# First version of a two-phase raw Bass kernel for cross-attention and a mixture-of-experts FFN, with software-pipelined engine loops and hand-placed semaphores

A Trainium2 kernel in raw Bass, reviewed for correctness before it was run.

## The reference

~~~python
import numpy as np
import jax
import jax.numpy as jnp
def _softmax(x, axis=-1):
    return jax.nn.softmax(x, axis=axis)
def _gelu(x):
    return jax.nn.gelu(x, approximate=True)
def _silu(x):
    return jax.nn.silu(x)
def _sigmoid(x):
    return jax.nn.sigmoid(x)
def _layernorm(x, axis=-1, eps=1e-05):
    m = jnp.mean(x, axis=axis, keepdims=True)
    v = jnp.var(x, axis=axis, keepdims=True)
    return (x - m) / jnp.sqrt(v + eps)
def _scatter_add(tgt, idx, src, axis=0):
    return tgt.at[idx].add(src)
def _segment_sum(src, seg, n):
    return jax.ops.segment_sum(src, seg, n)
kernel_name = 'mk_xattn_ffn_d1_seqx_r4_cf1e5e'
def setup_inputs(seed: int=0):
    np.random.seed(seed)
    _w = jnp.asarray
    def _rec_inputs():
        import jax
        import jax.numpy as jnp
        _rk = jax.random.key(seed)
        x = -0.0002928 + 1 * jax.random.normal(jax.random.fold_in(_rk, 1), (16, 512, 256), jnp.float32)
        _lenS = 512 - jax.random.randint(jax.random.fold_in(_rk, 7), (16,), 0, max(1, 512 // 4) + 1, jnp.int32)
        _lenS2 = 64 - jax.random.randint(jax.random.fold_in(_rk, 8), (16,), 0, max(1, 64 // 4) + 1, jnp.int32)
        _ctx_1024P = jax.random.normal(jax.random.fold_in(_rk, 11), (16, 16, 256), jnp.float32)
        _ctx_1024c = jax.random.dirichlet(jax.random.fold_in(_rk, 511), 0.3 * jnp.ones((16,), jnp.float32), (16, 64))
        _ctx_1024t = jnp.einsum('bsk,bkd->bsd', _ctx_1024c, _ctx_1024P)
        _ctx_1024t = _ctx_1024t * jax.lax.rsqrt(jnp.mean(jnp.square(_ctx_1024t)) + 1e-12) * 0.953939
        ctx_1024 = -1.39393e-06 + 0.999914 * (_ctx_1024t + 0.3 * jax.random.normal(jax.random.fold_in(_rk, 611), (16, 64, 256), jnp.float32))
        return (x, ctx_1024)
    x, ctx_1024 = _rec_inputs()
    def _L0_xattn_setup():
        import jax, jax.numpy as jnp
        import numpy as np
        B, N, D_MODEL, H, DH = (2, 512, 256, 16, 64)
        SCALE = DH ** (-0.5)
        key = jax.random.key(seed)
        ks = jax.random.split(key, 6)
        def lin(k, fan_in, shape):
            return jax.random.normal(k, shape, dtype=jnp.float32) / np.sqrt(fan_in)
        return {'x': jax.random.normal(ks[0], (B, N, D_MODEL), dtype=jnp.float32), 'context': jax.random.normal(ks[1], (B, N, D_MODEL), dtype=jnp.float32), 'Wq': lin(ks[2], D_MODEL, (D_MODEL, H * DH)), 'Wk': lin(ks[3], D_MODEL, (D_MODEL, H * DH)), 'Wv': lin(ks[4], D_MODEL, (D_MODEL, H * DH)), 'Wo': lin(ks[5], H * DH, (H * DH, D_MODEL)), 'bo': jnp.zeros((D_MODEL,), dtype=jnp.float32)}
    _L0_xattn_all = _L0_xattn_setup()
    _L0_xattn_in = {k: v for k, v in _L0_xattn_all.items() if k in ('Wq', 'Wk', 'Wv', 'Wo', 'bo')}
    del _L0_xattn_all
    def _L0_ffn_setup():
        import jax, jax.numpy as jnp
        import numpy as np
        from jax import lax
        DIM = 256
        INTER = 128
        N_EXPERTS = 16
        TOPK = 4
        ROUTE_SCALE = 2.5
        VOCAB = 8000
        def _silu_and_mul(gu):
            gate, up = jnp.split(gu, 2, axis=-1)
            return jax.nn.silu(gate) * up
        key = jax.random.key(seed)
        ks = jax.random.split(key, 8)
        x = jax.random.normal(ks[0], (2, 128, DIM), dtype=jnp.float32)
        input_ids = jax.random.randint(ks[1], (2, 128), 0, VOCAB)
        s = 0.02
        gate_w = jax.random.normal(ks[2], (N_EXPERTS, DIM), dtype=jnp.float32) * s
        gate_b = jax.random.normal(ks[3], (N_EXPERTS,), dtype=jnp.float32) * s
        w13 = jax.random.normal(ks[4], (N_EXPERTS, 2 * INTER, DIM), dtype=jnp.float32) * s
        w2 = jax.random.normal(ks[5], (N_EXPERTS, DIM, INTER), dtype=jnp.float32) * s
        w13_s = jax.random.normal(ks[6], (2 * INTER, DIM), dtype=jnp.float32) * s
        w2_s = jax.random.normal(ks[7], (DIM, INTER), dtype=jnp.float32) * s
        return {'x': x, 'input_ids': input_ids, 'gate_w': gate_w, 'gate_b': gate_b, 'w13': w13, 'w2': w2, 'w13_s': w13_s, 'w2_s': w2_s}
    _L0_ffn_all = _L0_ffn_setup()
    _L0_ffn_in = {k: v for k, v in _L0_ffn_all.items() if k in ('input_ids', 'gate_w', 'gate_b', 'w13', 'w2', 'w13_s', 'w2_s')}
    del _L0_ffn_all
    return {'x': x, 'ctx_1024': ctx_1024, 'L0_xattn_Wq': _L0_xattn_in['Wq'], 'L0_xattn_Wk': _L0_xattn_in['Wk'], 'L0_xattn_Wv': _L0_xattn_in['Wv'], 'L0_xattn_Wo': _L0_xattn_in['Wo'], 'L0_xattn_bo': _L0_xattn_in['bo'], 'L0_ffn_input_ids': _L0_ffn_in['input_ids'], 'L0_ffn_gate_w': _L0_ffn_in['gate_w'], 'L0_ffn_gate_b': _L0_ffn_in['gate_b'], 'L0_ffn_w13': _L0_ffn_in['w13'], 'L0_ffn_w2': _L0_ffn_in['w2'], 'L0_ffn_w13_s': _L0_ffn_in['w13_s'], 'L0_ffn_w2_s': _L0_ffn_in['w2_s']}
def reference(x, ctx_1024, L0_xattn_Wq, L0_xattn_Wk, L0_xattn_Wv, L0_xattn_Wo, L0_xattn_bo, L0_ffn_input_ids, L0_ffn_gate_w, L0_ffn_gate_b, L0_ffn_w13, L0_ffn_w2, L0_ffn_w13_s, L0_ffn_w2_s):
    import jax
    import jax.numpy as jnp
    def _L0_xattn_ref(x, context, Wq, Wk, Wv, Wo, bo):
        import jax, jax.numpy as jnp
        import numpy as np
        B, N, D_MODEL, H, DH = (2, 512, 256, 16, 64)
        SCALE = DH ** (-0.5)
        b, n, _ = x.shape
        m = context.shape[1]
        q = (x @ Wq).reshape(b, n, H, DH)
        k = (context @ Wk * SCALE).reshape(b, m, H, DH)
        v = (context @ Wv).reshape(b, m, H, DH)
        scores = jnp.einsum('bihd,bjhd->bhij', q, k)
        attn = jax.nn.softmax(scores, axis=-1)
        out = jnp.einsum('bhij,bjhd->bihd', attn, v)
        out = out.reshape(b, n, H * DH)
        return out @ Wo + bo
    def _L0_ffn_ref(x, input_ids, gate_w, gate_b, w13, w2, w13_s, w2_s):
        import jax, jax.numpy as jnp
        import numpy as np
        from jax import lax
        DIM = 256
        INTER = 128
        N_EXPERTS = 16
        TOPK = 4
        ROUTE_SCALE = 2.5
        VOCAB = 8000
        def _silu_and_mul(gu):
            gate, up = jnp.split(gu, 2, axis=-1)
            return jax.nn.silu(gate) * up
        B, S, D = x.shape
        xt = x.reshape(-1, D)
        T = xt.shape[0]
        scores = jax.nn.sigmoid(xt.astype(jnp.float32) @ gate_w.T)
        biased = scores + gate_b
        _, idx = lax.top_k(biased, TOPK)
        w = jnp.take_along_axis(scores, idx, axis=-1)
        w = w / jnp.sum(w, axis=-1, keepdims=True)
        w = w * ROUTE_SCALE
        comb = jnp.zeros((T, N_EXPERTS), jnp.float32)
        comb = comb.at[jnp.arange(T)[:, None], idx].add(w)
        comb = comb.astype(x.dtype)
        def expert_body(y, args):
            w13_e, w2_e, c_e = args
            h = _silu_and_mul(xt @ w13_e.T)
            return (y + c_e[:, None] * (h @ w2_e.T), None)
        y, _ = lax.scan(expert_body, jnp.zeros_like(xt), (w13, w2, comb.T))
        y = y + _silu_and_mul(xt @ w13_s.T) @ w2_s.T
        return y.astype(x.dtype).reshape(B, S, D)
    x = x + _L0_xattn_ref(_layernorm(x, axis=-1), ctx_1024, L0_xattn_Wq, L0_xattn_Wk, L0_xattn_Wv, L0_xattn_Wo, L0_xattn_bo)
    x = x + _L0_ffn_ref(_layernorm(x, axis=-1), L0_ffn_input_ids, L0_ffn_gate_w, L0_ffn_gate_b, L0_ffn_w13, L0_ffn_w2, L0_ffn_w13_s, L0_ffn_w2_s)
    return x
_drawn_inputs = setup_inputs
def setup_inputs(seed=0):
    import zlib
    import numpy as np
    out = dict(_drawn_inputs(seed))
    spreads = {'L0_xattn_bo': (0.0, 0.1)}
    factors = {'L0_ffn_gate_w': 5.138,
     'L0_ffn_gate_b': 8.0,
     'L0_ffn_w13': 4.356,
     'L0_ffn_w2': 4.349,
     'L0_ffn_w13_s': 5.461,
     'L0_ffn_w2_s': 5.46}
    for name, (base, spread) in spreads.items():
        noise = np.random.default_rng([zlib.crc32(name.encode()), seed]).standard_normal(out[name].shape)
        drawn = base * np.exp(spread * noise) if base else spread * noise
        out[name] = jnp.asarray(drawn.astype(out[name].dtype))
    for name, factor in factors.items():
        out[name] = (out[name] * factor).astype(out[name].dtype)
    return out
~~~

## The kernel

A first version; none has passed the check yet.

Phase A folds Wq into the keys and Wo into the values per batch, so that scores are one matmul chain per half and attention output is one matmul chain per token tile. It then normalises, routes, and writes the residual, the transposed activations and the expert weights to scratch. All small PE jobs share two PSUM banks in strict alternation, and job numbers worked out in Python give every wait value on `side_full` and `side_read`. Phase B runs all sixteen experts and the shared one with split high and low F32R operands, pipelined over up-projection, transpose and down-projection.

~~~python
from contextlib import ExitStack
import concourse.bass as bass
from concourse import mybir
F32 = mybir.dt.float32
F32R = mybir.dt.float32r
ALU = mybir.AluOpType
ACT = mybir.ActivationFunctionType
AX = mybir.AxisListType
P = 128
B, N, D = 16, 512, 256
H, DH = 16, 64
C = 64
KD = D // P
PAIRS = H // 2
HC = H * C
TILES = B * N // P
TPB = N // P
E, I, TOPK = 16, 128, 4
EA = E + 1
SCALE = DH ** -0.5
ROUTE_SCALE = 2.5
EPS = 1e-5
BODY = 2 * TPB
TURNS = TILES // BODY
BASE_E = 2.718281828459045
NEVER = 3.0e38
def build(nc, x, ctxT, wq, wk, wv, wo, bo, gateT, gate_b, w13, w2, w13_s, w2_s, out):
    x_t = x.rearrange("b (t p) d -> (b t) p d", p=P)
    out_t = out.rearrange("b (t p) d -> (b t) p d", p=P)
    scratch = {
        "k": nc.dram_tensor("keys_scratch", [B, P, PAIRS, C], F32).ap(),
        "v": nc.dram_tensor("values_scratch", [B, P, PAIRS, C], F32).ap(),
        "x1": nc.dram_tensor("x1_scratch", [TILES, P, D], F32).ap(),
        "xn2T": nc.dram_tensor("xn2T_scratch", [TILES, P, KD, P], F32).ap(),
        "comb": nc.dram_tensor("comb_scratch", [TILES, P, E], F32).ap(),
    }
    with ExitStack() as outer:
        ident = outer.enter_context(nc.sbuf_tensor("ident", [P, P], F32))
        with ExitStack() as ctx:
            phase_a(nc, ctx, x_t, ctxT, wq, wk, wv, wo, bo, gateT, gate_b, ident, scratch)
        with ExitStack() as ctx:
            phase_b(nc, ctx, w13, w2, w13_s, w2_s, ident, scratch, out_t)
def turns(eng, body, count, drain, step):
    for u in range(body):
        step(0, u)
    with eng.Fori(1, count - 1) as i:
        for u in range(body):
            step(i, u)
    for u in range(body):
        step(count - 1, u)
    for u in range(drain):
        step(count, u)
QUARTER = [["T0", "T1", "U0"], ["G0", "G1", "U1"], ["G2", "G3", "U2"], ["U3"]]
PREP_ORDER = ["T0", "T1", "G0", "G1", "G2", "G3", "U0", "U1", "U2", "U3"]
OWN = [("O", 0), ("XT", 1), ("RT", 2)]
def side_jobs(m):
    prep = QUARTER[m % TPB] if m + TPB - m % TPB < TILES else []
    return list(prep) + [name for name, lag in OWN if 0 <= m - lag < TILES]
def jobs_before(m):
    return len(PREP_ORDER) + sum(len(side_jobs(w)) for w in range(m))
PER_TURN = jobs_before(3 * BODY) - jobs_before(2 * BODY)
class Job:
    def __init__(self, turn, at):
        self.count, self.before, self.bank = turn * PER_TURN + (at + 1), turn * (PER_TURN // 2) + at // 2, at % 2
        self.first = isinstance(turn, int) and turn == 0 and at < 2
def side_job(i, u, name):
    if isinstance(i, int):
        m = i * BODY + u
        return Job(0, jobs_before(m) + side_jobs(m).index(name))
    m = 2 * BODY + u
    return Job(i, jobs_before(m) + side_jobs(m).index(name) - 2 * PER_TURN)
def prep_job(i, u, name):
    if isinstance(i, int) and i * BODY + u < TPB:
        return Job(0, PREP_ORDER.index(name))
    quarter = [name in q for q in QUARTER].index(True)
    return side_job(i, u // TPB * TPB - TPB + quarter, name)
def valid(i, u, d):
    return 0 <= i * BODY + u + d < TILES if isinstance(i, int) else True
def prepares(i, u):
    return not isinstance(i, int) or i * BODY + u + TPB - u % TPB < TILES
def after_first(i, u):
    return not isinstance(i, int) or i * BODY + u >= 1
def phase_a(nc, ctx, x_t, ctxT, wq, wk, wv, wo, bo, gateT, gate_b, ident, scratch):
    k_d, v_d, x1_d, xn2T_d, comb_d = (scratch[k] for k in ("k", "v", "x1", "xn2T", "comb"))
    def sb(name, shape, dt=F32):
        return ctx.enter_context(nc.sbuf_tensor(name, shape, dt))
    def sem(name):
        return ctx.enter_context(nc.semaphore(name))
    bo_b = sb("bo_b", [P, D])
    gb_b = sb("gb_b", [P, TPB, E])
    gate = sb("gate", [P, KD, E])
    base_e = sb("base_e", [P, E])
    minus_half = sb("minus_half", [P, 2])
    wqT = sb("wqT", [P, PAIRS, D])
    wo_s = sb("wo_s", [P, PAIRS, D])
    wk_s = sb("wk_s", [P, KD, H * DH])
    wv_s = sb("wv_s", [P, KD, H * DH])
    ctx_s = sb("ctx_s", [P, KD, B * C])
    kv_stage = sb("kv_stage", [P, 4, N])
    xin = sb("xin", [P, 4, D])
    xres = sb("xres", [P, 2, D])
    xn = sb("xn", [P, 2, TPB, D])
    xnT = sb("xnT", [P, 2, KD, N])
    keys = sb("keys", [P, 2, PAIRS, C])
    vbd = sb("vbd", [P, 2, PAIRS, P])
    G = sb("G", [P, 2, KD, HC])
    U = sb("U", [P, 2, PAIRS, D])
    probs = sb("probs", [P, 2, HC])
    probsT = sb("probsT", [P, 2, PAIRS, P])
    x1 = sb("x1", [P, 2, D])
    xn2 = sb("xn2", [P, 2, D])
    xn2T = sb("xn2T", [P, 2, KD, P])
    rowmax = sb("rowmax", [P, 2, H])
    rowsum = sb("rowsum", [P, 2, H])
    rowinv = sb("rowinv", [P, 2, H])
    bn = sb("bn", [P, 2, 2, 6])
    mv = sb("mv", [P, 2, 2, 2])
    veps = sb("veps", [P, 2, 2])
    rstd = sb("rstd", [P, 2, 2])
    neglog = sb("neglog", [P, 2, E])
    explog = sb("explog", [P, 2, TPB, E])
    denom = sb("denom", [P, TPB, E])
    score = sb("score", [P, TPB, E])
    biased = sb("biased", [P, TPB, E])
    top8 = sb("top8", [P, TPB, 8])
    rest = sb("rest", [P, TPB, E])
    picked = sb("picked", [P, TPB, E])
    weight = sb("weight", [P, TPB, E])
    wsum = sb("wsum", [P, TPB])
    winv = sb("winv", [P, TPB])
    comb = sb("comb", [P, 2, TPB, E])
    S = ctx.enter_context(nc.psum_tensor("S", [P, 2, HC], F32))
    PT = ctx.enter_context(nc.psum_tensor("PT", [P, PAIRS, P], F32))
    side = ctx.enter_context(nc.psum_tensor("side", [P, 2, N], F32))
    consts_in = sem("consts_in")
    wkv_in = sem("wkv_in")
    proj_full = sem("proj_full")
    proj_read = sem("proj_read")
    kv_stored = [sem(f"kv_stored{i}") for i in range(4)]
    xin_in = [sem(f"xin_in{i}") for i in range(4)]
    xres_in = [sem(f"xres_in{i}") for i in range(2)]
    kv_in = [sem(f"kv_in{i}") for i in range(2)]
    x1_stored = [sem(f"x1_stored{i}") for i in range(2)]
    xn2T_stored = [sem(f"xn2T_stored{i}") for i in range(2)]
    comb_stored = [sem(f"comb_stored{i}") for i in range(2)]
    ident_zero = sem("ident_zero")
    vbd_zero = sem("vbd_zero")
    consts_set = sem("consts_set")
    bn_done = sem("bn_done")
    stats_ready = sem("stats_ready")
    veps_ready = sem("veps_ready")
    rstd_ready = sem("rstd_ready")
    xn_ready = sem("xn_ready")
    xn2_ready = sem("xn2_ready")
    S_full = sem("S_full")
    max_ready = sem("max_ready")
    shifted = sem("shifted")
    exp_done = sem("exp_done")
    sum_ready = sem("sum_ready")
    inv_ready = sem("inv_ready")
    probs_ready = sem("probs_ready")
    residual_ready = sem("residual_ready")
    scored = sem("scored")
    biased_ready = sem("biased_ready")
    top_ready = sem("top_ready")
    picked_ready = sem("picked_ready")
    weight_ready = sem("weight_ready")
    wsum_ready = sem("wsum_ready")
    PT_full = sem("PT_full")
    probsT_ready = sem("probsT_ready")
    side_full = sem("side_full")
    side_read = [sem("side_read0"), sem("side_read1")]
    explog_ready = sem("explog_ready")
    comb_ready = sem("comb_ready")
    CONSTS = 16 * (4 + TPB)
    block = ctx.enter_context(nc.Block())
    def unloaded(eng, job):
        eng.wait_ge(side_read[job.bank], job.before + 1)
    def bank_free(eng, job):
        if not job.first:
            eng.wait_ge(side_read[job.bank], job.before)
    @block.sync
    def _(sp):
        for to, of in (wk_s, wk), (wv_s, wv):
            sp.dma_start(to[:], of.rearrange("(k p) n -> p k n", p=P)).then_inc(wkv_in, 16)
        sp.dma_start(ctx_s[:], ctxT.rearrange("(k p) n -> p k n", p=P)).then_inc(wkv_in, 16)
        for m in range(4):
            sp.dma_start(xin[:, m], x_t[m]).then_inc(xin_in[m], 16)
        sp.dma_start(wqT[:], wq.rearrange("(h p) n -> p h n", p=P)).then_inc(consts_in, 16)
        sp.dma_start(wo_s[:], wo.rearrange("(h p) n -> p h n", p=P)).then_inc(consts_in, 16)
        sp.dma_start(gate[:], gateT.rearrange("(k p) n -> p k n", p=P)).then_inc(consts_in, 16)
        sp.dma_start(bo_b[:], bo.rearrange("(a d) -> a d", a=1).to_broadcast([P, D])).then_inc(consts_in, 16)
        for t in range(TPB):
            sp.dma_start(gb_b[:, t], gate_b.rearrange("(a d) -> a d", a=1).to_broadcast([P, E])).then_inc(consts_in, 16)
        for m in range(4, 8):
            sp.wait_ge(xn_ready, m - 3)
            sp.dma_start(xin[:, m % 4], x_t[m]).then_inc(xin_in[m % 4], 16)
        for j in range(4 * PAIRS):
            to, pair, half = (k_d, v_d)[j // (2 * PAIRS)], j // 2 % PAIRS, j % 2
            sp.wait_ge(proj_read, j + 1)
            sp.dma_start(to[half * 8:half * 8 + 8, :, pair, :].rearrange("b p c -> p b c"),
                         kv_stage[:, j % 4].rearrange("p (b c) -> p b c", c=C)).then_inc(kv_stored[j % 4], 16)
        for s in range(4):
            sp.wait_ge(kv_stored[s], 16 * PAIRS)
        def load_kv(b, s):
            sp.dma_start(keys[:, s], k_d[b]).then_inc(kv_in[s], 16)
            for h in range(2):
                rows = slice(h * DH, h * DH + DH)
                sp.dma_start(vbd[rows, s, :, h * C:h * C + C], v_d[b, rows]).then_inc(kv_in[s], 16)
        sp.wait_ge(vbd_zero, 1)
        load_kv(0, 0)
        load_kv(1, 1)
        sp.dma_start(xres[:, 0], x_t[0]).then_inc(xres_in[0], 16)
        def step(i, u):
            n = i * BODY + u
            if u % TPB == 0 and valid(i, u, 2 * TPB):
                b = i * 2 + u // TPB
                sp.wait_ge(side_full, prep_job(i, u, "U3").count)
                load_kv(b + 2, u // TPB)
            if valid(i, u, 8):
                sp.wait_ge(xn_ready, n + 5)
                sp.dma_start(xin[:, u % 4], x_t[n + 8]).then_inc(xin_in[u % 4], 16)
            if valid(i, u, 1):
                if after_first(i, u):
                    unloaded(sp, side_job(i, u - 1, "O"))
                sp.dma_start(xres[:, (u + 1) % 2], x_t[n + 1]).then_inc(xres_in[(u + 1) % 2], 16)
            if valid(i, u, -2):
                unloaded(sp, side_job(i, u - 2, "O"))
                sp.dma_start(x1_d[n - 2], x1[:, u % 2]).then_inc(x1_stored[u % 2], 16)
                unloaded(sp, side_job(i, u - 1, "XT"))
                sp.dma_start(xn2T_d[n - 2], xn2T[:, u % 2]).then_inc(xn2T_stored[u % 2], 16)
            if u % TPB == 2 and valid(i, u, -3):
                b = i * 2 + (u - 6) // TPB
                sp.wait_ge(comb_ready, b + 1)
                s = (u - 6) // TPB % 2
                for t in range(TPB):
                    sp.dma_start(comb_d[b * TPB + t], comb[:, s, t]).then_inc(comb_stored[s], 16)
        turns(sp, BODY, TURNS, 3, step)
        for s in range(2):
            sp.wait_ge(x1_stored[s], 16 * TILES // 2)
            sp.wait_ge(xn2T_stored[s], 16 * TILES // 2)
            sp.wait_ge(comb_stored[s], 16 * TPB * B // 2)
    @block.tensor
    def _(pe):
        pe.wait_ge(wkv_in, 48)
        for j in range(4 * PAIRS):
            w, pair, half = (wk_s, wv_s)[j // (2 * PAIRS)], j // 2 % PAIRS, j % 2
            if j >= 4:
                pe.wait_ge(proj_read, j - 3)
            for k in range(KD):
                mm = pe.matmul(S[:, j // 2 % 2, j % 2 * N:j % 2 * N + N], w[:, k, pair * P:pair * P + P],
                               ctx_s[:, k, half * N:half * N + N], start=(k == 0), stop=(k == KD - 1))
            mm.then_inc(proj_full, 1)
        pe.wait_ge(proj_read, 4 * PAIRS)
        pe.wait_ge(consts_in, CONSTS)
        pe.wait_ge(consts_set, 1)
        def prepare(name, s, job, tiles, loads):
            j, o = int(name[1]), side[:, job.bank]
            bank_free(pe, job)
            if name[0] == "T":
                pe.wait_ge(xn_ready, tiles)
                for t in range(TPB):
                    mm = pe.transpose(o[:, t * P:t * P + P], xn[:, s, t, j * P:j * P + P], ident[:])
            elif name[0] == "G":
                k, h = j // 2, j % 2
                rows = slice(h * DH, h * DH + DH)
                pe.wait_ge(kv_in[s], loads)
                for pair in range(PAIRS):
                    mm = pe.matmul(o[:, pair * C:pair * C + C], wqT[rows, pair, k * P:k * P + P],
                                   keys[rows, s, pair, :], start=True, stop=True)
            else:
                pe.wait_ge(kv_in[s], loads)
                for q in range(2):
                    mm = pe.matmul(o[:, q * D:q * D + D], vbd[:, s, 2 * j + q, :], wo_s[:, 2 * j + q, :],
                                   start=True, stop=True)
            mm.then_inc(side_full, 1)
        def scores(i, u):
            s, t = u // TPB % 2, u % TPB
            unloaded(pe, prep_job(i, u, "G2"))
            unloaded(pe, prep_job(i, u, "G3"))
            for half in range(2):
                for k in range(KD):
                    mm = pe.matmul(S[:, u % 2, half * N:half * N + N], xnT[:, s, k, t * P:t * P + P],
                                   G[:, s, k, half * N:half * N + N], start=(k == 0), stop=(k == KD - 1))
            mm.then_inc(S_full, 1)
        for name in PREP_ORDER:
            prepare(name, 0, prep_job(0, 0, name), TPB, 48)
        scores(0, 0)
        def step(i, u):
            n = i * BODY + u
            if valid(i, u, 1):
                if after_first(i, u):
                    pe.wait_ge(shifted, n)
                scores(i, u + 1)
            if prepares(i, u):
                q = u // TPB + 1
                for name in QUARTER[u % TPB]:
                    prepare(name, q % 2, side_job(i, u, name), i * BODY + (TPB * q + TPB), i * 48 + (48 * (q // 2) + 48))
            if valid(i, u, 0):
                pe.wait_ge(probs_ready, n + 1)
                if after_first(i, u):
                    pe.wait_ge(probsT_ready, n * 2)
                for pair in range(PAIRS):
                    mm = pe.transpose(PT[:, pair, :], probs[:, u % 2, pair * P:pair * P + P], ident[:])
                    if pair % 4 == 3:
                        mm.then_inc(PT_full, 1)
                job = side_job(i, u, "O")
                bank_free(pe, job)
                unloaded(pe, prep_job(i, u, "U3"))
                unloaded(pe, prep_job(i, u, "U1"))
                pe.wait_ge(probsT_ready, n * 2 + 2)
                for pair in range(PAIRS):
                    mm = pe.matmul(side[:, job.bank, 0:D], probsT[:, u % 2, pair, :], U[:, u // TPB % 2, pair, :],
                                   start=(pair == 0), stop=(pair == PAIRS - 1))
                mm.then_inc(side_full, 1)
            if valid(i, u, -1):
                job = side_job(i, u, "XT")
                bank_free(pe, job)
                pe.wait_ge(xn2_ready, n)
                for k in range(KD):
                    mm = pe.transpose(side[:, job.bank, k * P:k * P + P], xn2[:, (u - 1) % 2, k * P:k * P + P], ident[:])
                mm.then_inc(side_full, 1)
            if valid(i, u, -2):
                job = side_job(i, u, "RT")
                bank_free(pe, job)
                unloaded(pe, side_job(i, u - 1, "XT"))
                for k in range(KD):
                    mm = pe.matmul(side[:, job.bank, 0:E], xn2T[:, u % 2, k, :], gate[:, k, :],
                                   start=(k == 0), stop=(k == KD - 1))
                mm.then_inc(side_full, 1)
        turns(pe, BODY, TURNS, 3, step)
    @block.scalar
    def _(act):
        for j in range(4 * PAIRS):
            act.wait_ge(proj_full, j + 1)
            if j >= 4:
                act.wait_ge(kv_stored[j % 4], 16 * (j // 4))
            act.mul(kv_stage[:, j % 4], S[:, j // 2 % 2, j % 2 * N:j % 2 * N + N],
                    SCALE if j < 2 * PAIRS else 1.0).then_inc(proj_read, 1)
        def unload(name, s, job):
            j, o = int(name[1]), side[:, job.bank]
            act.wait_ge(side_full, job.count)
            if name[0] == "T":
                act.copy(xnT[:, s, j, :], o).then_inc(side_read[job.bank], 1)
            elif name[0] == "G":
                k, h = j // 2, j % 2
                act.copy(G[:, s, k].rearrange("p (r h c) -> p r h c", h=2, c=C)[:, :, h, :],
                         o.rearrange("p (r c) -> p r c", c=C)).then_inc(side_read[job.bank], 1)
            else:
                act.copy(U[:, s, 2 * j:2 * j + 2, :], o.rearrange("p (q d) -> p q d", q=2))\
                   .then_inc(side_read[job.bank], 1)
        def exponentials(u, tiles):
            act.wait_ge(shifted, tiles)
            act.activation(probs[:, u % 2], probs[:, u % 2], ACT.Exp).then_inc(exp_done, 1)
        for name in PREP_ORDER:
            unload(name, 0, prep_job(0, 0, name))
        exponentials(0, 1)
        def step(i, u):
            n = i * BODY + u
            if prepares(i, u):
                for name in QUARTER[u % TPB]:
                    unload(name, (u // TPB + 1) % 2, side_job(i, u, name))
            if valid(i, u, 0):
                for half in range(2):
                    act.wait_ge(PT_full, n * 2 + (half + 1))
                    pairs = slice(half * PAIRS // 2, (half + 1) * PAIRS // 2)
                    act.copy(probsT[:, u % 2, pairs], PT[:, pairs]).then_inc(probsT_ready, 1)
            if valid(i, u, 1):
                exponentials(u + 1, n + 2)
            if valid(i, u, -1):
                job = side_job(i, u, "XT")
                act.wait_ge(side_full, job.count)
                if valid(i, u, -3):
                    act.wait_ge(xn2T_stored[(u - 1) % 2], i * (8 * BODY) + 16 * ((u - 1) // 2))
                act.copy(xn2T[:, (u - 1) % 2], side[:, job.bank, 0:D].rearrange("p (k t) -> p k t", k=KD))\
                   .then_inc(side_read[job.bank], 1)
        turns(act, BODY, TURNS, 3, step)
    @block.gpsimd
    def _(pool):
        pool.memset(vbd[:], 0.0).then_inc(vbd_zero, 1)
        pool.memset(minus_half[:], -0.5)
        pool.memset(base_e[:], BASE_E)
        pool.memset(ident[:], 0.0).then_inc(ident_zero, 1)
        pool.wait_ge(ident_zero, 1)
        pool.affine_select(out=ident[:], in_=ident[:], compare_op=ALU.not_equal, fill=1.0, base=0,
                           pattern=[[-1, P]], channel_multiplier=1).then_inc(consts_set, 1)
        def reciprocal_deviation(slot, norms, steps):
            pool.wait_ge(stats_ready, steps)
            pool.tensor_scalar(veps[:, slot, norms], mv[:, slot, norms, 1], EPS, None, ALU.add).then_inc(veps_ready, 1)
            pool.wait_ge(veps_ready, steps)
            pool.tensor_tensor(rstd[:, slot, norms], veps[:, slot, norms], minus_half[:, norms], ALU.pow)\
                .then_inc(rstd_ready, 1)
        def residual(u, loads):
            pool.wait_ge(xres_in[u % 2], loads)
            pool.tensor_tensor(xres[:, u % 2], xres[:, u % 2], bo_b[:], ALU.add).then_inc(residual_ready, 1)
        for m in range(8):
            reciprocal_deviation(m % 2, slice(1, 2), m + 1)
        pool.wait_ge(consts_in, CONSTS)
        residual(0, 16)
        def step(i, u):
            n = i * BODY + u
            norms = slice(0 if valid(i, u, -1) else 1, 2 if valid(i, u, 8) else 1)
            if norms.start < norms.stop:
                reciprocal_deviation(u % 2, norms, n + 9)
            if valid(i, u, 1):
                residual(u + 1, i * (8 * BODY) + 16 * ((u + 1) // 2 + 1))
            if valid(i, u, -2):
                unloaded(pool, side_job(i, u, "RT"))
                if u % TPB == 2 and valid(i, u, -2 - 2 * TPB):
                    pool.wait_ge(comb_ready, i * 2 + ((u - 2) // TPB - 1))
                pool.tensor_tensor(explog[:, (u - 2) // TPB % 2, (u - 2) % TPB], base_e[:], neglog[:, u % 2], ALU.pow)\
                    .then_inc(explog_ready, 1)
        turns(pool, BODY, TURNS, 3, step)
    @block.vector
    def _(dve):
        def first_stats(u, loads):
            dve.wait_ge(xin_in[u % 4], loads)
            return dve.bn_stats(bn[:, u % 2, 1], xin[:, u % 4])
        def normalise(to, of, slot, norm):
            return dve.tensor_scalar(to, of, mv[:, slot, norm, 0:1], rstd[:, slot, norm:norm + 1], ALU.subtract, ALU.mult)
        def shift(u, tiles):
            scores = S[:, u % 2].rearrange("p (h c) -> p h c", c=C)
            dve.wait_ge(S_full, tiles)
            dve.tensor_reduce(rowmax[:, u % 2], scores, AX.X, ALU.max).then_inc(max_ready, 1)
            dve.wait_ge(max_ready, tiles)
            dve.tensor_tensor(probs[:, u % 2].rearrange("p (h c) -> p h c", c=C), scores,
                              rowmax[:, u % 2].unsqueeze(2).to_broadcast([P, H, C]), ALU.subtract).then_inc(shifted, 1)
        def divide(u, tiles):
            p = probs[:, u % 2].rearrange("p (h c) -> p h c", c=C)
            dve.wait_ge(exp_done, tiles)
            dve.tensor_reduce(rowsum[:, u % 2], p, AX.X, ALU.add).then_inc(sum_ready, 1)
            dve.wait_ge(sum_ready, tiles)
            dve.reciprocal(rowinv[:, u % 2], rowsum[:, u % 2]).then_inc(inv_ready, 1)
            dve.wait_ge(inv_ready, tiles)
            dve.tensor_tensor(p, p, rowinv[:, u % 2].unsqueeze(2).to_broadcast([P, H, C]), ALU.mult)\
               .then_inc(probs_ready, 1)
        for m in range(8):
            first_stats(m, 16 * (m // 4 + 1)).then_inc(bn_done, 1)
            dve.wait_ge(bn_done, m + 1)
            dve.bn_aggr(mv[:, m % 2, 1], bn[:, m % 2, 1]).then_inc(stats_ready, 1)
            dve.wait_ge(rstd_ready, m + 1)
            normalise(xn[:, m // TPB, m % TPB], xin[:, m % 4], m % 2, 1).then_inc(xn_ready, 1)
        dve.wait_ge(consts_in, CONSTS)
        shift(0, 1)
        divide(0, 1)
        def route(s, b, have_before):
            dve.wait_ge(explog_ready, b * TPB + TPB)
            dve.tensor_scalar(denom[:], explog[:, s], 1.0, None, ALU.add).then_inc(scored, 1)
            dve.wait_ge(scored, b * 2 + 1)
            dve.reciprocal(score[:], denom[:]).then_inc(scored, 1)
            dve.wait_ge(scored, b * 2 + 2)
            dve.tensor_tensor(biased[:], score[:], gb_b[:], ALU.add).then_inc(biased_ready, 1)
            dve.wait_ge(biased_ready, b + 1)
            for t in range(TPB):
                top = dve.max(top8[:, t], biased[:, t])
            top.then_inc(top_ready, 1)
            dve.wait_ge(top_ready, b * 2 + 1)
            dve.memset(top8[:, :, TOPK:8], NEVER).then_inc(top_ready, 1)
            dve.wait_ge(top_ready, b * 2 + 2)
            for t in range(TPB):
                top = dve.match_replace(rest[:, t], top8[:, t], biased[:, t], -NEVER)
            top.then_inc(picked_ready, 1)
            dve.wait_ge(picked_ready, b * 2 + 1)
            dve.tensor_tensor(picked[:], rest[:], biased[:], ALU.not_equal).then_inc(picked_ready, 1)
            dve.wait_ge(picked_ready, b * 2 + 2)
            dve.tensor_tensor(weight[:], picked[:], score[:], ALU.mult).then_inc(weight_ready, 1)
            dve.wait_ge(weight_ready, b + 1)
            dve.tensor_reduce(wsum[:], weight[:], AX.X, ALU.add).then_inc(wsum_ready, 1)
            dve.wait_ge(wsum_ready, b * 2 + 1)
            dve.reciprocal(winv[:], wsum[:]).then_inc(wsum_ready, 1)
            dve.wait_ge(wsum_ready, b * 2 + 2)
            if have_before:
                dve.wait_ge(comb_stored[s], (b - s) * (8 * TPB))
            dve.scalar_tensor_tensor(out=comb[:, s], in0=weight[:], scalar=ROUTE_SCALE,
                                     in1=winv[:].unsqueeze(2).to_broadcast([P, TPB, E]), op0=ALU.mult, op1=ALU.mult)\
               .then_inc(comb_ready, 1)
        def step(i, u):
            n = i * BODY + u
            second, first = valid(i, u, -1), valid(i, u, 8)
            if second:
                job = side_job(i, u - 1, "O")
                s = (u - 1) % 2
                dve.wait_ge(side_full, job.count)
                dve.wait_ge(residual_ready, n)
                if valid(i, u, -3):
                    dve.wait_ge(x1_stored[s], i * (8 * BODY) + 16 * ((u - 1) // 2))
                dve.tensor_tensor(x1[:, s], side[:, job.bank, 0:D], xres[:, s], ALU.add).then_inc(side_read[job.bank], 1)
                unloaded(dve, job)
                last = dve.bn_stats(bn[:, u % 2, 0], x1[:, s])
            if first:
                last = first_stats(u, i * 32 + 16 * (u // 4 + 3))
            if second or first:
                last.then_inc(bn_done, 1)
                dve.wait_ge(bn_done, n + 9)
                if second:
                    last = dve.bn_aggr(mv[:, u % 2, 0], bn[:, u % 2, 0])
                if first:
                    last = dve.bn_aggr(mv[:, u % 2, 1], bn[:, u % 2, 1])
                last.then_inc(stats_ready, 1)
            if valid(i, u, 1):
                shift(u + 1, n + 2)
            if second or first:
                dve.wait_ge(rstd_ready, n + 9)
            if second:
                normalise(xn2[:, (u - 1) % 2], x1[:, (u - 1) % 2], u % 2, 0).then_inc(xn2_ready, 1)
            if first:
                normalise(xn[:, u // TPB % 2, u % TPB], xin[:, u % 4], u % 2, 1).then_inc(xn_ready, 1)
            if valid(i, u, 1):
                divide(u + 1, n + 2)
            if valid(i, u, -2):
                job = side_job(i, u, "RT")
                dve.wait_ge(side_full, job.count)
                if valid(i, u, -4):
                    dve.wait_ge(explog_ready, n - 3)
                dve.tensor_scalar(neglog[:, u % 2], side[:, job.bank, 0:E], -1.0, None, ALU.mult)\
                   .then_inc(side_read[job.bank], 1)
            if u % TPB == 2 and valid(i, u, -3):
                route((u - 3) // TPB % 2, i * 2 + (u - 3) // TPB, valid(i, u, -3 - 2 * TPB))
        turns(dve, BODY, TURNS, 3, step)
JOBS = (EA + 1) // 2
B_BODY = 2 * JOBS
B_TURNS = TILES // 2
def phase_b(nc, ctx, w13, w2, w13_s, w2_s, ident, scratch, out_t):
    x1_d, xn2T_d, comb_d = (scratch[k] for k in ("x1", "xn2T", "comb"))
    def sb(name, shape, dt=F32):
        return ctx.enter_context(nc.sbuf_tensor(name, shape, dt))
    def sem(name):
        return ctx.enter_context(nc.semaphore(name))
    w13_hl = sb("w13_hl", [P, KD, 2, EA * 2 * I], F32R)
    w2_hl = sb("w2_hl", [P, EA, 2, D], F32R)
    stage = sb("stage", [P, 2, 3, D])
    xT = sb("xT", [P, 2, KD, P])
    xT_hl = sb("xT_hl", [P, 2, 2, KD, P], F32R)
    x1 = sb("x1_b", [P, 2, D])
    cw = sb("cw", [P, 2, E])
    gated = sb("gated", [P, 2, 2, I])
    hid = sb("hid", [P, 2, 2, I])
    hidT_hl = sb("hidT_hl", [P, 2, 2, 2 * P], F32R)
    part = sb("part", [P, D])
    y = sb("y", [P, 2, D])
    UP = ctx.enter_context(nc.psum_tensor("UP", [P, 3, 4 * I], F32))
    HT = ctx.enter_context(nc.psum_tensor("HT", [P, 3, 4 * P], F32))
    Y = ctx.enter_context(nc.psum_tensor("Y", [P, 2, 2 * D], F32))
    stage_in = [sem("stage_in0"), sem("stage_in1")]
    w_high = sem("w_high")
    w_low = sem("w_low")
    xT_in = [sem("xT_in0"), sem("xT_in1")]
    rest_in = [sem("rest_in0"), sem("rest_in1")]
    x_high = sem("x_high")
    x_low = sem("x_low")
    up_full = sem("up_full")
    gated_ready = sem("gated_ready")
    hid_ready = sem("hid_ready")
    ht_full = sem("ht_full")
    ht_high = sem("ht_high")
    ht_low = sem("ht_low")
    y_full = sem("y_full")
    part_ready = sem("part_ready")
    y_ready = sem("y_ready")
    y_stored = [sem("y_stored0"), sem("y_stored1")]
    block = ctx.enter_context(nc.Block())
    def ok(i, v, d):
        return 0 <= i * B_BODY + v + d < TILES * JOBS if isinstance(i, int) else True
    def tile_ok(i, u, d):
        return 0 <= i * 2 + u + d < TILES if isinstance(i, int) else True
    def some(value):
        return not isinstance(value, int) or value > 0
    @block.sync
    def _(sp):
        for e in range(EA):
            s = e % 2
            if e >= 2:
                sp.wait_ge(w_low, 2 * e - 2)
            a, b = (w13[:, e], w2[:, e]) if e < E else (w13_s, w2_s)
            sp.dma_start(stage[:, s, 0:KD], a.rearrange("(k p) n -> p k n", p=P)).then_inc(stage_in[s], 16)
            sp.dma_start(stage[:, s, KD], b).then_inc(stage_in[s], 16)
        def load_xT(u, n):
            sp.dma_start(xT[:, u % 2], xn2T_d[n]).then_inc(xT_in[u % 2], 16)
        def load_rest(u, n):
            sp.dma_start(x1[:, u % 2], x1_d[n]).then_inc(rest_in[u % 2], 16)
            sp.dma_start(cw[:, u % 2], comb_d[n]).then_inc(rest_in[u % 2], 16)
        load_xT(0, 0)
        load_xT(1, 1)
        load_rest(0, 0)
        def step(i, u):
            n = i * 2 + u
            if tile_ok(i, u, -1):
                sp.wait_ge(y_ready, n)
                sp.dma_start(out_t[n - 1], y[:, (u - 1) % 2]).then_inc(y_stored[(u - 1) % 2], 16)
            if tile_ok(i, u, 1):
                load_rest(u + 1, n + 1)
            if tile_ok(i, u, 2):
                sp.wait_ge(x_low, n + 1)
                load_xT(u, n + 2)
        turns(sp, 2, B_TURNS, 1, step)
        for s in range(2):
            sp.wait_ge(y_stored[s], 16 * TILES // 2)
    @block.tensor
    def _(pe):
        pe.wait_ge(w_high, 2 * EA)
        pe.wait_ge(w_low, 2 * EA)
        def step(i, v):
            g = i * B_BODY + v
            if ok(i, v, 0):
                n, j, s = i * 2 + v // JOBS, v % JOBS, v // JOBS % 2
                if j == 0:
                    pe.wait_ge(x_low, n + 1)
                if some(g - 2):
                    pe.wait_ge(hid_ready, g - 2)
                cols = slice(2 * j * 2 * I, min(2 * j + 2, EA) * 2 * I)
                width = cols.stop - cols.start
                passes = [(xh, wh, k) for xh, wh in ((0, 0), (0, 1), (1, 0)) for k in range(KD)]
                for xh, wh, k in passes:
                    mm = pe.matmul(UP[:, v % 3, 0:width], xT_hl[:, s, xh, k], w13_hl[:, k, wh, cols],
                                   start=((xh, wh, k) == passes[0]), stop=((xh, wh, k) == passes[-1]))
                mm.then_inc(up_full, 1)
            if ok(i, v, -1):
                if some(g - 3):
                    pe.wait_ge(ht_low, g - 3)
                pe.wait_ge(hid_ready, g)
                for q in range(1 if (v - 1) % JOBS == JOBS - 1 else 2):
                    mm = pe.transpose(HT[:, (v - 1) % 3, q * P:q * P + P], hid[:, (v - 1) % 2, q], ident[:])
                mm.then_inc(ht_full, 1)
            if ok(i, v, -2):
                n, j, s = i * 2 + (v - 2) // JOBS, (v - 2) % JOBS, (v - 2) // JOBS % 2
                if j == 0 and tile_ok(i, (v - 2) // JOBS, -2):
                    pe.wait_ge(y_ready, n - 1)
                pe.wait_ge(ht_low, g - 1)
                for q in range(1 if j == JOBS - 1 else 2):
                    e, last = 2 * j + q, j == JOBS - 1
                    pe.matmul(Y[:, s], hidT_hl[:, v % 2, 0, q * P:q * P + P], w2_hl[:, e].rearrange("p a d -> p (a d)"),
                              start=(e == 0), stop=last)
                    mm = pe.matmul(Y[:, s, 0:D], hidT_hl[:, v % 2, 1, q * P:q * P + P], w2_hl[:, e, 0],
                                   start=False, stop=last, skip_group_check=True)
                if j == JOBS - 1:
                    mm.then_inc(y_full, 1)
        turns(pe, B_BODY, B_TURNS, 3, step)
    @block.scalar
    def _(act):
        for e in range(EA):
            s = e % 2
            act.wait_ge(stage_in[s], 32 * (e // 2 + 1))
            act.copy(w13_hl[:, :, 0, e * 2 * I:(e + 1) * 2 * I], stage[:, s, 0:KD]).then_inc(w_high, 1)
            act.copy(w2_hl[:, e, 0], stage[:, s, KD]).then_inc(w_high, 1)
        def split(u, tiles, loads):
            act.wait_ge(xT_in[u % 2], loads)
            act.copy(xT_hl[:, u % 2, 0], xT[:, u % 2]).then_inc(x_high, 1)
        split(0, 1, 16)
        def step(i, v):
            g = i * B_BODY + v
            if ok(i, v, 0):
                j = v % JOBS
                width = 1 if j == JOBS - 1 else 2
                act.wait_ge(up_full, g + 1)
                if some(g - 1):
                    act.wait_ge(hid_ready, g - 1)
                up = UP[:, v % 3].rearrange("p (q s i) -> p q s i", q=2, s=2)
                act.activation(gated[:, v % 2, 0:width], up[:, 0:width, 0], ACT.Silu).then_inc(gated_ready, 1)
                if j == 4 and tile_ok(i, v // JOBS, 1):
                    u = v // JOBS + 1
                    split(u, 0, i * 16 + 16 * (u // 2 + 1))
            if ok(i, v, -1):
                width = 1 if (v - 1) % JOBS == JOBS - 1 else 2
                act.wait_ge(ht_full, g)
                act.copy(hidT_hl[:, (v - 1) % 2, 0, 0:width * P], HT[:, (v - 1) % 3, 0:width * P]).then_inc(ht_high, 1)
        turns(act, B_BODY, B_TURNS, 3, step)
    @block.vector
    def _(dve):
        for e in range(EA):
            s = e % 2
            dve.wait_ge(w_high, 2 * e + 2)
            high = w13_hl[:, :, 0, e * 2 * I:(e + 1) * 2 * I]
            dve.tensor_tensor(w13_hl[:, :, 1, e * 2 * I:(e + 1) * 2 * I], stage[:, s, 0:KD], high.bitcast(F32), ALU.subtract)\
               .then_inc(w_low, 1)
            dve.tensor_tensor(w2_hl[:, e, 1], stage[:, s, KD], w2_hl[:, e, 0].bitcast(F32), ALU.subtract).then_inc(w_low, 1)
        def split(u, tiles):
            dve.wait_ge(x_high, tiles)
            dve.tensor_tensor(xT_hl[:, u % 2, 1], xT[:, u % 2], xT_hl[:, u % 2, 0].bitcast(F32), ALU.subtract).then_inc(x_low, 1)
        split(0, 1)
        def step(i, v):
            g = i * B_BODY + v
            if ok(i, v, 0):
                j, u = v % JOBS, v // JOBS
                if j == 0:
                    dve.wait_ge(rest_in[u % 2], i * 32 + 32)
                dve.wait_ge(gated_ready, g + 1)
                if some(g - 1):
                    dve.wait_ge(ht_full, g - 1)
                up = UP[:, v % 3].rearrange("p (q s i) -> p q s i", q=2, s=2)
                if j == JOBS - 1:
                    last = dve.tensor_tensor(hid[:, v % 2, 0], up[:, 0, 1], gated[:, v % 2, 0], ALU.mult)
                else:
                    for q in range(2):
                        e = 2 * j + q
                        last = dve.scalar_tensor_tensor(out=hid[:, v % 2, q], in0=up[:, q, 1], scalar=cw[:, u % 2, e:e + 1],
                                                        in1=gated[:, v % 2, q], op0=ALU.mult, op1=ALU.mult)
                last.then_inc(hid_ready, 1)
                if j == 4 and tile_ok(i, u, 1):
                    split(u + 1, i * 2 + (u + 2))
            if ok(i, v, -1):
                width = 1 if (v - 1) % JOBS == JOBS - 1 else 2
                dve.wait_ge(ht_high, g)
                dve.tensor_tensor(hidT_hl[:, (v - 1) % 2, 1, 0:width * P], HT[:, (v - 1) % 3, 0:width * P],
                                  hidT_hl[:, (v - 1) % 2, 0, 0:width * P].bitcast(F32), ALU.subtract).then_inc(ht_low, 1)
            if v % JOBS == 2 and tile_ok(i, v // JOBS, -1):
                u = v // JOBS - 1
                n = i * 2 + u
                dve.wait_ge(y_full, n + 1)
                dve.tensor_tensor(part[:], Y[:, u % 2, 0:D], x1[:, u % 2], ALU.add).then_inc(part_ready, 1)
                dve.wait_ge(part_ready, n + 1)
                if tile_ok(i, u, -2):
                    dve.wait_ge(y_stored[u % 2], i * 16 + 16 * (u // 2))
                dve.tensor_tensor(y[:, u % 2], Y[:, u % 2, D:2 * D], part[:], ALU.add).then_inc(y_ready, 1)
        turns(dve, B_BODY, B_TURNS, 3, step)
def kernel(**inputs):
    import numpy as np
    import concourse.bacc as bacc
    from concourse.bass_utils import run_bass_kernel_spmd
    a = {k: np.asarray(v) for k, v in inputs.items()}
    arrays = {
        "x": a["x"],
        "ctxT": a["ctx_1024"].reshape(B * C, D).T,
        "wq": a["L0_xattn_Wq"].T,
        "wk": a["L0_xattn_Wk"],
        "wv": a["L0_xattn_Wv"],
        "wo": a["L0_xattn_Wo"],
        "bo": a["L0_xattn_bo"],
        "gateT": a["L0_ffn_gate_w"].T,
        "gate_b": a["L0_ffn_gate_b"],
        "w13": a["L0_ffn_w13"].transpose(2, 0, 1),
        "w2": a["L0_ffn_w2"].transpose(2, 0, 1),
        "w13_s": a["L0_ffn_w13_s"].T,
        "w2_s": a["L0_ffn_w2_s"].T,
    }
    nc = bacc.Bacc("TRN2", target_bir_lowering=False, num_devices=1)
    feeds, args = {}, {}
    for name, value in arrays.items():
        value = np.ascontiguousarray(value)
        feeds[f"in_{name}"] = value
        args[name] = nc.dram_tensor(f"in_{name}", value.shape, mybir.dt.from_np(value.dtype), kind="ExternalInput").ap()
    args["out"] = nc.dram_tensor("out_y", (B, N, D), F32, kind="ExternalOutput").ap()
    build(nc, **args)
    r = run_bass_kernel_spmd(nc, [feeds], core_ids=[0])
    return r.results[0]["out_y"]
~~~

## The check

The check is the build for the chip, then a run in the instruction-level simulator with its race detector on. The run must end, and the outputs must be finite and agree with the reference within bounds. The ways it can end:

A. it passes
B. a data race: two accesses to the same memory (SBUF, PSUM or DRAM) that nothing orders, a PSUM bank conflict among them
C. a semaphore race: a wait that different increments can meet, or an increment or clear that is not ordered with a wait and can change what the wait sees
D. deadlock or hang: instructions wait on each other for ever, whether the build finds the cycle, the simulator stops, or the run times out
E. NaN or inf turns up in an output or on the way
F. wrong values: finite, but they differ from the reference by more than the check allows
G. a read of memory that was never written or still holds another tile's data, or an access out of bounds
H. the build refuses the kernel: no space, an operand or instruction that the hardware rules do not allow, or a check of the builder such as low-precision accumulation
I. the chip stops the program with an error

## The review, before the run

**Space.** Phase A needs about 165 KiB per partition and phase B about 130 KiB. PSUM is exactly eight banks in each phase: S 4, PT 2, side 2; then UP 3, HT 3, Y 2.

**Algebra and layout.** These were checked and look right:
- `G` is Wq_h K_h^T, with heads interleaved by the `(r h c)` rearrange.
- `vbd` is block diagonal, and its zeros are kept because only the diagonal blocks are loaded.
- `U` rows match the `probsT` rows.
- The `w13` and `w2` transposes match `stage`.
- Y's high and low halves are added in the two final adds.

**S banks.** `pe.wait_ge(shifted, n)` frees the slot of tile n-1 before `scores(i, u + 1)`. The projection reuses bank j%4 after `proj_read` reaches j-3. Safe.

**PT.** The halves are separate banks, guarded by `probsT_ready >= 2n` and by `PT_full`. Safe.

**SBUF rings.**
- `xin` is reloaded after `xn_ready >= n+5`.
- `xres` is reloaded after O of tile n-1 is unloaded.
- `keys` and `vbd` are reloaded after that batch's U3.
- `probs`, `xn` and `xn2` are ordered through later PE increments that DVE waits for.
- DMA counts agree: `consts_in` 128, `kv_in` 48 per load, `kv_stored` 128 per slot.

**Loop arithmetic.** A steady turn has 44 side jobs, so bank parity survives turns. Turn 0 has 41, which the offset `- 2 * PER_TURN` absorbs. The symbolic `have_before` at i=1, u=2 gives a wait for 0, which is harmless.

**The side banks (least trusted).** `bank_free` makes PE wait until every earlier job on that bank is unloaded. Because the banks alternate, each job waits for the job two places earlier. `side_jobs` ends with O, XT, RT, so RT of a step takes the bank that O of the same step has just filled.

The unloaders are:
- ACT for T, G, U and XT.
- DVE for O and RT.

DVE unloads O one step late, with `job = side_job(i, u - 1, "O")`. It unloads RT in the same step, with `job = side_job(i, u, "RT")` followed by `dve.wait_ge(side_full, job.count)`.

With numbers, the prologue uses jobs 0–9.

| Step | Jobs |
|---|---|
| 0 | T0 10, T1 11, U0 12, O 13 |
| 1 | G0 14, G1 15, U1 16, O 17, XT 18 |
| 2 | G2 19, G3 20, U2 21, O 22, XT 23, RT 24 |

RT is job 24, on bank 0, with `before` = 12. The even jobs 0 to 22 are exactly twelve, and the last of them is O of step 2. So PE at RT waits for `side_read[0] >= 12`, and the twelfth increment is DVE's `x1` add for tile 2. That add is at the head of DVE step 3.

DVE at the end of step 2 is waiting for `side_full >= 25`, which is the increment of job 24 itself. PE waits for DVE step 3, and DVE cannot leave step 2 until PE issues RT. No other engine unloads an O job, and both streams run in order.

Everything before this point can proceed:
- O of step 1 (job 17) is unloaded at the start of DVE step 2.
- PE then runs G2 to XT.
- ACT copies PT and makes the exponentials of tile 3.
- DVE finishes `divide` for tile 3 and stops at the RT wait.

Pool then stops at `unloaded(pool, side_job(i, u, "RT"))`, and SP and ACT drain behind them. The first RT is the first occurrence, so the stall comes in the peeled turn, before any `Fori` trip.

**Things that could come first.** A race before step 2 was looked for and not found. `side_read` is incremented by two engines, but every pair is ordered through PE's bank wait and `side_full`. The build risks are the Pool `pow` in `tensor_tensor`, the argument order of `tensor_reduce`, register-valued waits and F32R typing. None shows a definite violation. The phase B numerics lie after the stall.

Chances: A 2%, B 3%, C 2%, D 83%, E 1%, F 1%, G 1%, H 6%, I 1%.

Forecast: D

## The result

The version deadlocked.

~~~text
DeadlockException: Deadlock detected!
simulate(): machine quiescent with 22 timeline(s) still parked — deadlock:
  core 0 I-173: parked on SemWait { wait: SyncWait { sync_type: semaphore, id: 148, ant_name: Some("side_read0"), wait_mode: sem_ge_imm, wait_value: Some(12), wait_reg: None }, receive_overhead_ns: 0 }
  core 0 I-2256: parked on SemWait { wait: SyncWait { sync_type: semaphore, id: 147, ant_name: Some("side_full"), wait_mode: sem_ge_imm, wait_value: Some(26), wait_reg: None }, receive_overhead_ns: 8 }
  core 0 I-2258: parked on DeviceAcquire { device: Engine { engine: Activation, component: WAIT_STAGE }, role: OTHER, parts: DeviceParts { mask: 65535, mode: 0 } }
  core 0 I-2260: parked on DeviceAcquire { device: Engine { engine: Activation, component: WAIT_STAGE }, role: OTHER, parts: DeviceParts { mask: 65535, mode: 0 } }
  core 0 I-2262: parked on DeviceAcquire { device: Engine { engine: Activation, component: WAIT_STAGE }, role: OTHER, parts: DeviceParts { mask: 65535, mode: 0 } }
  core 0 I-2264: parked on DeviceAcquire { device: Engine { engine: Activation, component: WAIT_STAGE }, role: OTHER, parts: DeviceParts { mask: 65535, mode: 0 } }
  core 0 I-2734: parked on SemWait { wait: SyncWait { sync_type: semaphore, id: 148, ant_name: Some("side_read0"), wait_mode: sem_ge_imm, wait_value: Some(13), wait_reg: None }, receive_overhead_ns: 35 }
  core 0 I-2736: parked on DeviceAcquire { device: Engine { engine: Pool, component: WAIT_STAGE }, role: OTHER, parts: DeviceParts { mask: 65535, mode: 0 } }
  core 0 I-2738: parked on DeviceAcquire { device: Engine { engine: Pool, component: WAIT_STAGE }, role: OTHER, parts: DeviceParts { mask: 65535, mode: 0 } }
  core 0 I-2740: parked on DeviceAcquire { device: Engine { engine: Pool, component: WAIT_STAGE }, role: OTHER, parts: DeviceParts { mask: 65535, mode: 0 } }
  core 0 I-2742: parked on DeviceAcquire { device: Engine { engine: Pool, component: WAIT_STAGE }, role: OTHER, parts: DeviceParts { mask: 65535, mode: 0 } }
  core 0 I-2744: parked on DeviceAcquire { device: Engine { engine: Pool, component: WAIT_STAGE }, role: OTHER, parts: DeviceParts { mask: 65535, mode: 0 } }
  core 0 I-2746: parked on DeviceAcquire { device: Engine { engine: Pool, component: WAIT_STAGE }, role: OTHER, parts: DeviceParts { mask: 65535, mode: 0 } }
  core 0 I-2748: parked on DeviceAcquire { device: Engine { engine: Pool, component: WAIT_STAGE }, role: OTHER, parts: DeviceParts { mask: 65535, mode: 0 } }
[cut]
~~~

## The repair

A later version passed the same check. Against the failing version:

~~~diff
--- before.py
+++ after.py
@@ -52,7 +52,7 @@
         step(count, u)
 QUARTER = [["T0", "T1", "U0"], ["G0", "G1", "U1"], ["G2", "G3", "U2"], ["U3"]]
 PREP_ORDER = ["T0", "T1", "G0", "G1", "G2", "G3", "U0", "U1", "U2", "U3"]
-OWN = [("O", 0), ("XT", 1), ("RT", 2)]
+OWN = [("RT", 2), ("O", 0), ("XT", 1)]
 def side_jobs(m):
     prep = QUARTER[m % TPB] if m + TPB - m % TPB < TILES else []
     return list(prep) + [name for name, lag in OWN if 0 <= m - lag < TILES]
@@ -91,6 +91,8 @@
     gate = sb("gate", [P, KD, E])
     base_e = sb("base_e", [P, E])
     minus_half = sb("minus_half", [P, 2])
+    eps = sb("eps", [P, 2])
+    waited = sb("waited", [P, 2, 1])
     wqT = sb("wqT", [P, PAIRS, D])
     wo_s = sb("wo_s", [P, PAIRS, D])
     wk_s = sb("wk_s", [P, KD, H * DH])
@@ -296,6 +298,14 @@
                 q = u // TPB + 1
                 for name in QUARTER[u % TPB]:
                     prepare(name, q % 2, side_job(i, u, name), i * BODY + (TPB * q + TPB), i * 48 + (48 * (q // 2) + 48))
+            if valid(i, u, -2):
+                job = side_job(i, u, "RT")
+                bank_free(pe, job)
+                unloaded(pe, side_job(i, u - 1, "XT"))
+                for k in range(KD):
+                    mm = pe.matmul(side[:, job.bank, 0:E], xn2T[:, u % 2, k, :], gate[:, k, :],
+                                   start=(k == 0), stop=(k == KD - 1))
+                mm.then_inc(side_full, 1)
             if valid(i, u, 0):
                 pe.wait_ge(probs_ready, n + 1)
                 if after_first(i, u):
@@ -319,14 +329,6 @@
                 pe.wait_ge(xn2_ready, n)
                 for k in range(KD):
                     mm = pe.transpose(side[:, job.bank, k * P:k * P + P], xn2[:, (u - 1) % 2, k * P:k * P + P], ident[:])
-                mm.then_inc(side_full, 1)
-            if valid(i, u, -2):
-                job = side_job(i, u, "RT")
-                bank_free(pe, job)
-                unloaded(pe, side_job(i, u - 1, "XT"))
-                for k in range(KD):
-                    mm = pe.matmul(side[:, job.bank, 0:E], xn2T[:, u % 2, k, :], gate[:, k, :],
-                                   start=(k == 0), stop=(k == KD - 1))
                 mm.then_inc(side_full, 1)
         turns(pe, BODY, TURNS, 3, step)
     @block.scalar
@@ -379,6 +381,7 @@
     def _(pool):
         pool.memset(vbd[:], 0.0).then_inc(vbd_zero, 1)
         pool.memset(minus_half[:], -0.5)
+        pool.memset(eps[:], EPS)
         pool.memset(base_e[:], BASE_E)
         pool.memset(ident[:], 0.0).then_inc(ident_zero, 1)
         pool.wait_ge(ident_zero, 1)
@@ -386,7 +389,7 @@
                            pattern=[[-1, P]], channel_multiplier=1).then_inc(consts_set, 1)
         def reciprocal_deviation(slot, norms, steps):
             pool.wait_ge(stats_ready, steps)
-            pool.tensor_scalar(veps[:, slot, norms], mv[:, slot, norms, 1], EPS, None, ALU.add).then_inc(veps_ready, 1)
+            pool.tensor_tensor(veps[:, slot, norms], mv[:, slot, norms, 1], eps[:, norms], ALU.add).then_inc(veps_ready, 1)
             pool.wait_ge(veps_ready, steps)
             pool.tensor_tensor(rstd[:, slot, norms], veps[:, slot, norms], minus_half[:, norms], ALU.pow)\
                 .then_inc(rstd_ready, 1)
@@ -413,6 +416,9 @@
         turns(pool, BODY, TURNS, 3, step)
     @block.vector
     def _(dve):
+        def wait_on_copy(sem, value, of):
+            dve.wait_ge(sem, value)
+            dve.tensor_copy(waited[:, 0:of.shape[1]], of)
         def first_stats(u, loads):
             dve.wait_ge(xin_in[u % 4], loads)
             return dve.bn_stats(bn[:, u % 2, 1], xin[:, u % 4])
@@ -450,13 +456,13 @@
             dve.reciprocal(score[:], denom[:]).then_inc(scored, 1)
             dve.wait_ge(scored, b * 2 + 2)
             dve.tensor_tensor(biased[:], score[:], gb_b[:], ALU.add).then_inc(biased_ready, 1)
-            dve.wait_ge(biased_ready, b + 1)
+            wait_on_copy(biased_ready, b + 1, biased[:, 0:1, 0:1])
             for t in range(TPB):
                 top = dve.max(top8[:, t], biased[:, t])
             top.then_inc(top_ready, 1)
             dve.wait_ge(top_ready, b * 2 + 1)
             dve.memset(top8[:, :, TOPK:8], NEVER).then_inc(top_ready, 1)
-            dve.wait_ge(top_ready, b * 2 + 2)
+            wait_on_copy(top_ready, b * 2 + 2, top8[:, 0:1, 0:1])
             for t in range(TPB):
                 top = dve.match_replace(rest[:, t], top8[:, t], biased[:, t], -NEVER)
             top.then_inc(picked_ready, 1)
@@ -477,6 +483,7 @@
         def step(i, u):
             n = i * BODY + u
             second, first = valid(i, u, -1), valid(i, u, 8)
+            norms = slice(0 if second else 1, 2 if first else 1)
             if second:
                 job = side_job(i, u - 1, "O")
                 s = (u - 1) % 2
@@ -491,7 +498,7 @@
                 last = first_stats(u, i * 32 + 16 * (u // 4 + 3))
             if second or first:
                 last.then_inc(bn_done, 1)
-                dve.wait_ge(bn_done, n + 9)
+                wait_on_copy(bn_done, n + 9, bn[:, u % 2, norms, 0:1])
                 if second:
                     last = dve.bn_aggr(mv[:, u % 2, 0], bn[:, u % 2, 0])
                 if first:
~~~

## Which parts matter

Each of these was run through the same check:

- only the part of the repair at lines 55 to 55 (from `OWN = [("O", 0), ("XT", 1), ("RT", 2)]`) of the failing version: failed with a data race ("PsumBankConflict: PSUM bank conflict (core 0): DVE READ(side) and the earlier PE WRITE(side) both use PSUM bank 7, partitions 0-31, and nothing orders them: the earlier instruction is PE instruction #2365 and engine DVE is only synchronized with PE instructions through #2364. Two engines may not access one 2048-byte PSUM bank within the same 32-partition quadrant at the same time, reads included and whether or not their bytes overlap (here partitions 0-127 on PE and 0-127 on DVE): the bank is one single-ported RAM per partition and the hardware does not ")
- only the part of the repair at lines 94 to 299 (from `wqT = sb("wqT", [P, PAIRS, D])`) of the failing version: deadlocked, as before
- the repair without its part at lines 55 to 55 (from `OWN = [("O", 0), ("XT", 1), ("RT", 2)]`) of the failing version: deadlocked, as before
- the repair without its part at lines 322 to 382 (from `mm.then_inc(side_full, 1)`) of the failing version: read memory that it had not written, or went out of bounds ("RuntimeError: Attempt to read data for sbuf tensor eps (id: 12) accessed memory that's uninitialized")
- the repair without its part at lines 453 to 459 (from `dve.wait_ge(biased_ready, b + 1)`) of the failing version: passed the check
- the repair without its part at lines 480 to 494 (from `if second:`) of the failing version: passed the check

## Why

**The fault.** Three pieces of code disagree: the bank numbering, the PE issue order and the DVE unload order.

- `OWN = [("O", 0), ("XT", 1), ("RT", 2)]` numbers O, XT, RT last in each step. Banks alternate by `at % 2`, so in every step that has all three, RT takes the bank that O of the same step has just filled.
- PE step u issues O, then XT, then RT. Before RT, `bank_free` waits for `side_read[job.bank]` to reach `job.before`, which counts that O.
- DVE step u begins by unloading O of the previous step (`side_job(i, u - 1, "O")`). Near its end it unloads RT of step u, after `dve.wait_ge(side_full, job.count)`. O of step u is unloaded only at the head of step u+1.

**In numbers.** Jobs 0–9 are the prologue, 10–13 step 0 and 14–18 step 1. Step 2 has G2 19, G3 20, U2 21, O 22, XT 23, RT 24.

RT is on bank 0 with `before` 12. The even jobs 0 to 22 number twelve, and the last is O of step 2.

In code order, PE stands at RT of step 2. DVE stands at the RT unload of step 2, which comes before its `x1` add for tile 2. PE needs that add as the twelfth `side_read0` increment. DVE needs `side_full` 25, which only PE's RT supplies.

**The tool's message.**
- ACT waits for `side_full` 26, which is job 25, U3 of step 3. ACT got past XT, job 23, so `side_full` reached 24.
- Pool waits for `side_read0` 13, which is the RT unload.
- I-173 waits for `side_read0` 12. Both PE's RT and SP's `unloaded(sp, side_job(i, u - 1, "O"))` in step 3 have this value. PE issues 186 matmuls and transposes by the end of step 1 alone, and SP's block is written first, so I-173 is most likely SP.

Either way the twelfth read of bank 0 never came. No printed entry can be tied to DVE's wait or PE's RT wait. They follow from the code, and the list is cut.

**The cure.** Two changes work together: the new order `[("RT", 2), ("O", 0), ("XT", 1)]`, and the move of PE's RT block ahead of O with the old block deleted.

Step 2 then has RT 22, O 23, XT 24. RT needs eleven reads of bank 0, the last being G3, job 20, which ACT unloads. In step 3, RT follows U3 and needs the previous XT, again ACT's. With no preparation jobs, RT needs the previous step's O, which DVE unloads at the head of the same step; in the second drain step, whose predecessor has no O, it needs the previous RT, which DVE unloads in the step before. The circle is gone, so this is a cure and not a silenced check.

**The part runs.**
- Line 55 alone gave a PSUM bank conflict: the numbers had changed, but PE still issued O, XT, RT.
- The part at lines 94 to 299 alone, which adds the early RT block and keeps the old one, deadlocked as before. So did the whole repair without line 55.
- Dropping the part at lines 322 to 382 removed `pool.memset(eps[:], EPS)` too. It failed on an unwritten `eps`, so it says nothing about keeping the old RT block.

**Not part of the fault.** The repair passed without the `wait_on_copy` calls in `route`, and it passed without the one on `bn_done` and `norms`. Each was left out separately; leaving out both is not run. The swap of Pool's `tensor_scalar` for `tensor_tensor` with `eps` has no run of its own, and nothing in the deadlock touches it.

The changes that the evidence and the code tie to the deadlock are line 55, the RT block ahead of O and the deletion of the old block. These three were not run by themselves, so it is not shown that they alone pass the check.

## On a chip

The chip would hang too: both waits are semaphore waits, and neither engine can reach the increment that the other needs. The Trainium skill's page on debugging hangs names an unsatisfiable set of semaphore waits as a cause, and its PSUM page gives VectorE a strict FIFO queue and TensorE matmuls that start and complete in program order. No run on a chip is shown.

## The review in hindsight

The review was right. The deciding step was to number the jobs of steps 0 to 2 and place both engines: "PE waits for DVE step 3, and DVE cannot leave step 2 until PE issues RT." Its predicted Pool stop at RT matches `side_read0` 13, and its account that ACT finishes the exponentials of tile 3 fits ACT's wait for `side_full` 26. It also put the stall in the peeled turn, before any `Fori` trip.

One figure is wrong without effect: "Phase A needs about 165 KiB per partition". The listed tiles add up to about 140 KiB. The review did not say where SP stops; SP's step 3 wait for `side_read0` 12 is the one most likely printed as I-173.

## What to carry to other kernels

Where several job kinds share a small ring of banks, write out for one step which earlier job each new job displaces, which engine unloads that job, and at which step of that engine's program. If the unloader is delayed by a step and also waits for the new job first, the two block each other. When job numbers are computed from a table, the table and the issue order must change together: here the table alone gave a PSUM bank conflict, and the part at lines 94 to 299, which adds an earlier RT under the old table, deadlocked as well.
